# A change to a kernel

A Trainium2 kernel in raw Bass. Each change is traced through the code before it is run; then its result is given, and at the end why.

## The inputs

From the reference program:

~~~python
kernel_name = 'mk_flamingo_gated_d1_seqx_r4_0b10ec'
~~~

The reference program's inputs, by name, type and shape:

~~~text
x: float32 [32, 100, 512]
ctx_2048: float32 [32, 361, 512]
mask_BxS2_ff1: float32 [32, 361]
g_xattn: float32 [1]
g_ffn: float32 [1]
L0_xattn_Wq: float32 [512, 512]
L0_xattn_bq: float32 [512]
L0_xattn_Wk: float32 [512, 512]
L0_xattn_bk: float32 [512]
L0_xattn_Wv: float32 [512, 512]
L0_xattn_bv: float32 [512]
L0_xattn_Wqf: float32 [64, 32]
L0_xattn_Wkf: float32 [64, 32]
L0_xattn_Wo: float32 [512, 512]
L0_xattn_bo: float32 [512]
L0_ffn_w_norm: float32 [512]
L0_ffn_w_gv: float32 [4096, 512]
L0_ffn_w_out: float32 [512, 2048]
~~~

## The kernel

This version passes the check below. Parts that the changes do not touch are left out, as marked.

~~~python
from contextlib import ExitStack
import concourse.bass as bass
from concourse import mybir
F32 = mybir.dt.float32
F32R = mybir.dt.float32r
BF16 = mybir.dt.bfloat16
ALU = mybir.AluOpType
ACT = mybir.ActivationFunctionType
AX_X = mybir.AxisListType.X
P = 128
EPS = 1e-5
DEN_EPS = 1e-8
# ... lines 13 to 16 left out
def flamingo_gated_layer(nc, a, out):
    B, SQ, H = a["x"].shape
    SK = a["ctx_2048"].shape[1]
    FD, HD = a["L0_xattn_Wqf"].shape
    NH = H // HD
    KC = H // P
    HPC = P // HD
    NP = NH // 2
    TT = token_tiles(SK)
    NT = len(TT)
    GB = 4
    NG = B // GB
    GQ = GB * SQ
    SKE = SK + SK % 2
    VW = HD + 1
    F4 = HPC * FD
# ... lines 33 to 36 left out
    GVC, OUTC = 2 * HID * H // (P * WC), HID * H // (P * WC)
    NCH = GVC + OUTC
    SUM_GROUPS = 2
    SUM_PER_SLOT = NCH // (SUM_GROUPS * GB)
    GV_GROUPS = SUM_GROUPS + GVC // GB
    assert SUM_PER_SLOT * SUM_GROUPS * GB == NCH and GV_GROUPS + OUTC // GB == NG and HID == 2 * WC
# ... lines 43 to 50 left out
    def sem(name):
        return top.enter_context(nc.semaphore(name))
    with top:
# ... lines 54 to 57 left out
        gates = top.enter_context(nc.sbuf_tensor("gates", [P, 4], F32))
        with ExitStack() as mem:
            def sb(name, shape, dt=F32):
                return mem.enter_context(nc.sbuf_tensor(name, shape, dt))
            ident = sb("ident", [P, P])
            ones = sb("ones", [P, P])
# ... lines 64 to 67 left out
            bias_col = sb("bias_col", [P, 2, KC])
            bv_bc = sb("bv_bc", [P, H])
# ... lines 70 to 72 left out
            ctxT = [(sb(f"ctxT{i}_hi", [P, KC, SKE], F32R), sb(f"ctxT{i}_lo", [P, KC, SKE], F32R)) for i in range(2)]
            kT = (sb("kT_hi", [P, KC, SK], F32R), sb("kT_lo", [P, KC, SK], F32R))
            kmap = sb("kmap", [P, NT, NH * FD])
# ... lines 76 to 80 left out
            carried = sb("carried", [P, 2])
# ... lines 82 to 84 left out
            kvT = sb("kvT", [P, NP * FD])
            kvbd = sb("kvbd", [P, NP, P])
            attn_sb = sb("attn_sb", [P, 2, KC, SQ])
            recip = sb("recip", [P, 2, 2, SQ])
            mask_nat = recip[0:B].rearrange("p a b t -> p (a b t)")[:, 0:SK]
            fmap_nat = attn_sb[0:FD].rearrange("p a c t -> p (a c t)")[:, 0:2 * P].rearrange("p (i d) -> p i d", i=2)
            w_stage = sb("w_stage", [P, 2, WC])
            ternb = sb("ternb", [P, WC], BF16)
            w_tile = sb("w_tile", [P, 2, WC], BF16)
            abs_sum = sb("abs_sum", [P, NCH])
            bank = [mem.enter_context(nc.psum_tensor(f"bank{i}", [P, 512], F32)) for i in range(8)]
# ... lines 96 to 103 stand in the diff
            w_st = sem("w_st")
            ident_ok, zeros_ok, zeroed = sem("ident_ok"), sem("zeros_ok"), sem("zeroed")
            setup_t, setup_hi, setup_lo = sem("setup_t"), sem("setup_hi"), sem("setup_lo")
            ctx_t, x_t, kt_mm, qt_mm, v_mm, kmap_mm, qmap_mm, kv_mm, kvt_t, attn_mm = (sem(n) for n in (
                "ctx_t", "x_t", "kt_mm", "qt_mm", "v_mm", "kmap_mm", "qmap_mm", "kv_mm", "kvt_t", "attn_mm"))
            wsum_mm, w_t = sem("wsum_mm"), sem("w_t")
            ctx_hi, x_hi, kt_hi, qt_hi, qmap_ok, kv_top, kvbd_top = (sem(n) for n in (
                "ctx_hi", "x_hi", "kt_hi", "qt_hi", "qmap_ok", "kv_top", "kvbd_top"))
            den_ok, asum_ok, ternb_ok, w_ok, tanh_ok = (sem(n) for n in ("den_ok", "asum_ok", "ternb_ok", "w_ok", "tanh_ok"))
            ctx_lo, x_lo, kt_lo, qt_lo, v_ok, kmap_ok, kv_bot, kvbd_bot, attn_ok, ln_step, xhat_ok, recip_ok = (
                sem(n) for n in ("ctx_lo", "x_lo", "kt_lo", "qt_lo", "v_ok", "kmap_ok", "kv_bot", "kvbd_bot",
                                 "attn_ok", "ln_step", "xhat_ok", "recip_ok"))
            tern_step, wstat_step = sem("tern_step"), sem("wstat_step")
            mask_ok, rstd_ok = sem("mask_ok"), sem("rstd_ok")
# ... lines 118 to 123 left out
            T_RING = {"sum": t_ring(False), "gv": t_ring(True), "out": t_ring(True), "last": t_ring(True, last=True)}
# ... lines 125 to 130 left out
            assert not len(T_RING["sum"]) % 2 and not len(T_RING["gv"]) % 2 and not len(M_RING) % 4
            EMPTIED = {
                "ctx": lambda g, r, i: (ctx_lo, (g * GB + r) * NT + i + 1),
                "x": lambda g, r, i: (x_lo, g * GB + i + 1),
                "w": lambda g, r, i: (w_ok, (g - SUM_GROUPS) * GB + r + 1),
# ... lines 136 to 141 left out
            def t_bank(mode, job):
                if mode == "start":
                    return bank[T_BANKS[(job[2] + NT) % 2]]
                return bank[T_BANKS[T_RING[mode].index(job) % 2]]
            def m_bank(job):
                return bank[M_BANKS[M_RING.index(job) % 4]]
            def wait_emptied(pe, ring, nb, g, job):
# ... lines 149 to 152 left out
                elif not (isinstance(g, int) and g == 0):
                    kind, r, i = ring[n - nb]
                    pe.wait_ge(*EMPTIED[kind](g - 1, r, i))
            def groups(eng, group):
                for g in range(SUM_GROUPS):
                    group(g, "sum")
                yield
                with eng.Fori(SUM_GROUPS, GV_GROUPS) as g:
# ... lines 161 to 164 left out
            def w_chunk(n):
                return w_gv_rows[n] if n < GVC else w_out_rows[(n - GVC) // 2, (n - GVC) % 2]
            START = [("k", kmap[:].rearrange("p t f -> p (t f)"), wk_ld)]
            LATER = [("v", qmap[:].rearrange("p n t -> p (n t)"), wv_ld),
                     ("q", w_stage[:].rearrange("p n i -> p (n i)"), wq_ld)]
            OUT_W = [("o", w_stage[:].rearrange("p n i -> p (n i)"), wo_ld)]
            SMALL_JOBS = 3
            START_DONE = KC + SMALL_JOBS
# ... lines 173 to 182 stand in the diff
                dst = kvbd[rows, :, :].rearrange("p (h j q) e -> p q h j e", q=2, h=2)
                for q in range(2):
                    val, key = q * FD + u * HD, (1 - q) * FD + u * HD
                    for to, frm in ((val, src[:, q, :, :, 0:HD]),
                                    (key, src[:, q, :, :, HD:VW].to_broadcast((FD, 2, NP // 4, HD)))):
                        if u == 0:
                            last = nc.scalar.activation(dst[:, q, :, :, to:to + HD], frm, ACT.Copy)
                        else:
                            last = nc.vector.tensor_copy(dst[:, q, :, :, to:to + HD], frm)
                return last
            with nc.Block() as block:
                @block.sync
                def _(sp):
                    def load_ctx(g, r):
                        b = g * GB + r
                        if not (isinstance(g, int) and g == 0 and r < 2):
                            sp.wait_ge(ctx_t, (b - 1) * NT)
                        dst, src = ctx_nat[:, r % 2], ctx_dram[b]
                        full = NT - 1
                        sp.dma_start(dst[:, 0:full, :], src[0:full * P, :].rearrange("(j p) d -> p j d", p=P)
                                     ).then_inc(ctx_ld[r % 2], 16)
                        sp.dma_start(dst[0:TT[-1][1], full, :], src[full * P:SK, :]).then_inc(ctx_ld[r % 2], 16)
                    def load_x(g):
                        if not (isinstance(g, int) and g == 0):
                            sp.wait_ge(x_t, g * GB)
                        sp.dma_start(x_nat[0:SQ, :, :], x_dram[bass.ds(g * GB, GB)].rearrange("r p d -> p r d")
                                     ).then_inc(x_ld, 16)
                    def store_attn(g, r):
                        b = g * GB + r - 1
                        sp.wait_ge(attn_ok, 4 * b + 4)
                        sp.dma_start(attn_dram[:, :, bass.ds(b * SQ, SQ)].rearrange("c p t -> p c t"),
                                     attn_sb[:, (r - 1) % 2]).then_inc(attn_st[(r - 1) % 2], 16)
                    def load_w(g, mode, r):
                        if mode == "sum":
                            for i in range(SUM_PER_SLOT):
                                n = (g * GB + r) * SUM_PER_SLOT + i
                                if n >= 2:
                                    sp.wait_ge(asum_ok, n - 1)
                                else:
                                    sp.wait_ge(setup_lo, LATER_DONE)
                                sp.dma_start(w_stage[:, n % 2, :] if n >= GVC else
# ... lines 224 to 226 left out
                        q = (g - SUM_GROUPS) * GB + r
                        if mode == "gv":
                            if r < 2:
                                sp.wait_ge(setup_t, OUT_W_DONE)
                            sp.dma_start(w_stage[:, r % 2, :].rearrange("p (m i) -> p m i", i=H),
                                         w_gv_rows[bass.ds(q, 1)].rearrange("n p m i -> (n p) m i")).then_inc(w_ld[r % 2], 16)
                        else:
                            sp.dma_start(w_stage[:, r % 2, :],
                                         w_out_rows[bass.ds((g - GV_GROUPS) * 2 + r // 2, 1), r % 2].rearrange("n p i -> (n p) i")
                                         ).then_inc(w_ld[r % 2], 16)
                    def store_w(g, mode, r):
                        q = (g - SUM_GROUPS) * GB + r
                        sp.wait_ge(w_ok, q + 1)
                        if mode == "gv":
                            dst = wgv_dram[:, :, bass.ds(q * 2 * P, 2 * P)]
                            src = w_tile[:, r % 2, :].rearrange("p (k o) -> p k o", k=KC)
                        else:
                            k0 = (r % 2) * (WC // P)
                            dst = wout_dram[:, k0:k0 + WC // P, bass.ds(((g - GV_GROUPS) * 2 + r // 2) * P, P)]
                            src = w_tile[:, r % 2, :].rearrange("p (k o) -> p k o", o=P)
                        sp.dma_start(dst, src).then_inc(w_st, 16)
                    def load_weight(n, item):
# ... lines 249 to 255 stand in the diff
                    def group(g, mode):
                        first = isinstance(g, int) and g == 0
                        for r in range(GB):
                            load_w(g, mode, r)
                            if r < 2:
                                load_ctx(g, r + 2)
                            elif mode != "last":
                                load_ctx(g + 1, r - 2)
                            if r == 1 and mode != "last":
                                load_x(g + 1)
# ... lines 266 to 276 stand in the diff
                @block.gpsimd
                def _(pool):
                    pool.memset(ident[:], 1.0).then_inc(ident_ok, 1)
                    pool.wait_ge(ident_ok, 1)
                    pool.affine_select(out=ident[:], in_=ident[:], compare_op=ALU.is_equal, fill=0.0, base=0,
                                       pattern=[[-1, P]], channel_multiplier=1).then_inc(ident_ok, 1)
                    pool.wait_ge(ident_ok, 2)
                    pool.tensor_copy(identb[:], ident[:]).then_inc(ident_ok, 1)
                    pool.memset(ones[:], 1.0).then_inc(ident_ok, 1)
                    pool.memset(vones[:, :, :, HD:VW], 1.0).then_inc(zeroed, 1)
                    pool.memset(kvT[:], 0.0).then_inc(zeroed, 1)
                    pool.memset(kvbd[:], 0.0).then_inc(zeroed, 1)
                    pool.memset(minus_half[:], -0.5).then_inc(zeroed, 1)
                    pool.memset(carried[:], 0.0).then_inc(zeroed, 1)
                    def mask_column(g, r):
                        b = g * GB + r
                        if isinstance(g, int) and g == 0 and r == 0:
                            pool.wait_ge(setup_lo, START_DONE)
                        if not (isinstance(g, int) and g == 0 and r < 2):
# ... lines 296 to 301 left out
                                           ).then_inc(rstd_ok, 1)
                    pool.wait_ge(zeroed, 5 + 4 * (SKE - SK))
                    rstd(0)
                    def group(g, mode):
                        for r in range(GB):
                            mask_column(g, r)
                            if r == 2 and mode != "last":
                                rstd(g + 1)
                    for _ in groups(pool, group):
# ... lines 311 to 326 stand in the diff
                                act.wait_ge(setup_t, n + 1)
                                nc.scalar.activation(wT[w][0][:, :, m * P:(m + 1) * P],
                                                     setup_bank(n)[:].rearrange("p (c o) -> p c o", c=KC),
                                                     ACT.Copy).then_inc(setup_hi, 1)
                                n += 1
                    setup_weights(0, START)
                    act.wait_ge(zeros_ok, 4)
                    for n, w in enumerate("qk", KC):
                        act.wait_ge(setup_t, n + 1)
                        for h in range(HPC):
# ... lines 337 to 344 stand in the diff
                        if j == 0 and not (isinstance(g, int) and g == 0 and r < 2):
                            act.wait_ge(v_mm, (b - 1) * NT)
                        act.wait_ge(ctx_t, b * NT + j + 1)
                        nc.scalar.activation(ctxT[r % 2][0][:, :, t0:t0 + n],
                                             t_bank(mode, ("ctx", r, j))[:].rearrange("p (c t) -> p c t", c=KC)[:, :, 0:n],
                                             ACT.Copy).then_inc(ctx_hi, 1)
                    def kv_rows(b):
                        act.wait_ge(kv_mm, b + 1)
                        nc.scalar.activation(kvT[0:VW, :], bank[KV_BANK][0:VW, :], ACT.Copy).then_inc(kv_top, 1)
# ... lines 354 to 356 left out
                    def denominators(b):
                        for w in range(2):
                            act.wait_ge(attn_mm, 2 * b + w + 1)
                            if not (isinstance(b, int) and b == 0):
                                act.wait_ge(attn_ok, 4 * b - 2 + 2 * w)
                            src = bank[ATTN_BANKS[w]][:, 0:4 * SQ].rearrange("p (j q t) -> p q j t", q=2, t=SQ)
                            for q in range(2):
                                to, frm = slice(q * FD, (q + 1) * FD), slice((1 - q) * FD, (2 - q) * FD)
                                last = nc.scalar.activation(recip[to, w, :, :], src[frm, q, :, :], ACT.Copy, bias=DEN_EPS)
                            last.then_inc(den_ok, 1)
                    def weights(g, mode, r):
                        if mode == "sum":
                            for i in range(SUM_PER_SLOT):
                                n = (g * GB + r) * SUM_PER_SLOT + i
                                act.wait_ge(w_ld[n % 2], (n // 2 + 1) * 16)
                                if n:
                                    act.wait_ge(asum_ok, n)
                                nc.scalar.activation(ternb[:], w_stage[:, n % 2, :], ACT.Abs,
                                                     accum_out=abs_sum[:, n:n + 1]).then_inc(asum_ok, 1)
                            return
                        q = (g - SUM_GROUPS) * GB + r
                        act.wait_ge(tern_step, 2 * q + 2)
                        nc.scalar.activation(ternb[:], w_stage[:, r % 2, :], ACT.Copy, bias=-ROUND).then_inc(ternb_ok, 1)
                    def weights_back(g, mode, r):
                        q = (g - SUM_GROUPS) * GB + r
# ... lines 382 to 387 left out
                    def group(g, mode):
                        first = isinstance(g, int) and g == 0
                        for r in range(GB):
                            b = g * GB + r
                            for c in range(KC):
                                act.wait_ge(kt_mm, b * KC + c + 1)
                                nc.scalar.activation(kT[0][:, c, :], m_bank(("kt", r, c))[:, 0:SK], ACT.Identity,
                                                     bias=bias_col[:, 1, c:c + 1]).then_inc(kt_hi, 1)
# ... lines 396 to 408 left out
                            if mode != "sum":
                                weights_back(g, mode, r)
                            if r == 0:
                                for c in range(KC):
                                    act.wait_ge(qt_mm, g * KC + c + 1)
                                    nc.scalar.activation(qT[0][:, c, :], m_bank(("qt", 0, c))[:, 0:GQ], ACT.Identity,
                                                         bias=bias_col[:, 0, c:c + 1]).then_inc(qt_hi, 1)
                            if not (first and r == 0):
                                kv_blocks(b - 1)
                                denominators(b - 1)
                            if r == 0:
                                for p in range(NP):
                                    act.wait_ge(qmap_mm, g * NP + p + 1)
# ... lines 422 to 427 stand in the diff
                    kv_blocks(B - 1)
                    denominators(B - 1)
                @block.vector
                def _(dve):
                    for w in "qk":
                        for part in range(2):
                            nc.vector.memset(bd[w][part][:].bitcast(F32), 0.0).then_inc(zeros_ok, 1)
                    nc.vector.memset(maskT[:], 0.0).then_inc(zeros_ok, 1)
                    if SKE > SK:
                        for pair in ctxT:
                            for part in pair:
                                nc.vector.memset(part[:, :, SK:SKE].bitcast(F32), 0.0).then_inc(zeroed, 1)
                    def setup_weights(n, items):
                        for w, _, _ in items:
                            for m in range(KC):
                                dve.wait_ge(setup_hi, n + 1 if n < START_DONE else n)
                                hi, lo = (t[:, :, m * P:(m + 1) * P] for t in wT[w])
                                nc.vector.tensor_tensor(lo, setup_bank(n)[:].rearrange("p (c o) -> p c o", c=KC),
                                                        hi.bitcast(F32), ALU.subtract).then_inc(setup_lo, 1)
# ... lines 447 to 449 left out
                    for n, w in enumerate("qk", KC):
                        dve.wait_ge(setup_hi, n + 1)
                        for h in range(HPC):
                            at = (slice(h * HD, (h + 1) * HD), slice(h * FD, (h + 1) * FD))
                            last = nc.vector.tensor_tensor(bd[w][1][at], setup_bank(n)[at[0], 0:FD],
                                                           bd[w][0][at].bitcast(F32), ALU.subtract)
                        last.then_inc(setup_lo, 1)
                    n = START_DONE - 1
                    dve.wait_ge(setup_t, n + 1)
# ... lines 459 to 466 stand in the diff
                        dve.wait_ge(ctx_hi, b * NT + j + 1)
                        hi, lo = (t[:, :, t0:t0 + n] for t in ctxT[r % 2])
                        nc.vector.tensor_tensor(lo, t_bank(mode, ("ctx", r, j))[:].rearrange("p (c t) -> p c t", c=KC)[:, :, 0:n],
                                                hi.bitcast(F32), ALU.subtract).then_inc(ctx_lo, 1)
                    def carrier():
                        nc.vector.tensor_copy(carried[:, 1:2], carried[:, 0:1])
                    def layernorm(g):
                        base = g * (GB + 2)
                        dve.wait_ge(x_ld, (g + 1) * 16)
# ... lines 476 to 490 left out
                    def kv_rows(b):
                        dve.wait_ge(kv_mm, b + 1)
                        nc.vector.tensor_copy(kvT[FD:FD + VW, :], bank[KV_BANK][FD:FD + VW, :]).then_inc(kv_bot, 1)
# ... lines 494 to 496 left out
                    def attn_out(g, r):
                        b, par = g * GB + r - 1, (r - 1) % 2
                        if not (isinstance(g, int) and (g == 0 and r < 3)):
                            dve.wait_ge(attn_st[par], (g * (GB // 2) + (r - 1 - par) // 2) * 16)
                        for w in range(2):
# ... lines 502 to 504 left out
                            src = bank[ATTN_BANKS[w]][:, 0:4 * SQ].rearrange("p (j q t) -> p q j t", q=2, t=SQ)
                            for q in range(2):
                                rows = slice(q * FD, (q + 1) * FD)
                                nc.vector.tensor_tensor(attn_sb[rows, par, 2 * w:2 * w + 2, :], src[rows, q, :, :],
                                                        recip[rows, w, :, :], ALU.mult).then_inc(attn_ok, 1)
                    def ternary(g, mode, r):
                        q = (g - SUM_GROUPS) * GB + r
                        buf = w_stage[:, r % 2, :]
                        dve.wait_ge(w_ld[r % 2], (NCH // 2 + (g - SUM_GROUPS) * (GB // 2) + r // 2 + 1) * 16)
# ... lines 514 to 517 left out
                    def group(g, mode):
                        first = isinstance(g, int) and g == 0
                        for r in range(GB):
                            b = g * GB + r
                            for c in range(KC):
                                dve.wait_ge(kt_hi, b * KC + c + 1)
                                nc.vector.scalar_tensor_tensor(kT[1][:, c, :], m_bank(("kt", r, c))[:, 0:SK], bias_col[:, 1, c:c + 1],
# ... lines 525 to 535 left out
                            if mode != "sum":
                                ternary(g, mode, r)
                            for j, (t0, n) in enumerate(TT):
                                dve.wait_ge(v_mm, b * NT + j + 1)
                                nc.vector.tensor_tensor(vones[0:n, j, :, 0:HD], m_bank(("v", r, j))[0:n, :].rearrange("p (h e) -> p h e", e=HD),
                                                        bv_bc[0:n, :].rearrange("p (h e) -> p h e", e=HD), ALU.add
# ... lines 542 to 544 left out
                            if r == 0:
                                for c in range(KC):
                                    dve.wait_ge(qt_hi, g * KC + c + 1)
                                    nc.vector.scalar_tensor_tensor(qT[1][:, c, :], m_bank(("qt", 0, c))[:, 0:GQ], bias_col[:, 0, c:c + 1],
# ... lines 549 to 564 left out
                    def weight_statistics():
                        dve.wait_ge(wsum_mm, 1)
                        nc.vector.tensor_reduce(wstat[:, 0, 0:1], bank[KV_BANK][:, 0:GVC], AX_X, ALU.add).then_inc(wstat_step, 1)
                        nc.vector.tensor_reduce(wstat[:, 1, 0:1], bank[KV_BANK][:, GVC:NCH], AX_X, ALU.add).then_inc(wstat_step, 1)
                        dve.wait_ge(wstat_step, 2)
                        for n, count in enumerate((2 * HID * H, HID * H)):
                            nc.vector.tensor_scalar(wstat[:, n, 1:2], wstat[:, n, 0:1], 1.0 / count, EPS, ALU.mult, ALU.max
                                                    ).then_inc(wstat_step, 1)
                        dve.wait_ge(wstat_step, 4)
                        for n in range(2):
                            nc.vector.reciprocal(wstat[:, n, 2:3], wstat[:, n, 1:2]).then_inc(wstat_step, 1)
                            nc.vector.tensor_scalar(wstat[:, n, 3:4], wstat[:, n, 1:2], 1.0 / QB, None, ALU.mult).then_inc(wstat_step, 1)
                        dve.wait_ge(wstat_step, 8)
                        dve.wait_ge(tanh_ok, 1)
                        nc.vector.tensor_scalar(wstat[:, 1, 3:4], wstat[:, 1, 3:4], gates[:, 3:4], None, ALU.mult).then_inc(wstat_step, 1)
# ... lines 580 to 585 stand in the diff
                    kv_rows(B - 1)
                    kv_blocks(B - 1)
                    attn_out(NG, 0)
                @block.tensor
                def _(pe):
                    def split_matmul(out_, steps):
                        for k, ((lh, ll), (rh, rl)) in enumerate(steps):
                            nc.tensor.matmul(out_, lh, rh, start=(k == 0), stop=False)
                            nc.tensor.matmul(out_, lh, rl, start=False, stop=False)
                            last = nc.tensor.matmul(out_, ll, rh, start=False, stop=(k == len(steps) - 1))
                        return last
# ... lines 597 to 607 stand in the diff
                                                               w_nat(flat)[:, m, c * P:(c + 1) * P], ident[:])
                                last.then_inc(setup_t, 1)
                                n += 1
                    setup_weights(0, START)
                    pe.wait_ge(small_ld, 16 * SMALL_LOADS)
                    for i in range(2):
                        n = KC + i
                        pe.wait_ge(setup_lo, n - 1)
                        nc.tensor.transpose(setup_bank(n)[:, 0:FD], fmap_nat[:, i, :], ident[0:FD, 0:FD]
                                            ).then_inc(setup_t, 1)
                    n += 1
                    pe.wait_ge(setup_lo, n - 1)
                    for j, (t0, tn) in enumerate(TT):
                        last = nc.tensor.transpose(setup_bank(n)[0:tn, j * B:(j + 1) * B],
                                                   mask_nat[:, t0:t0 + tn], ident[0:B, 0:B])
                    last.then_inc(setup_t, 1)
                    def t_take(g, mode, job):
# ... lines 625 to 627 left out
                        elif T_RING[mode].index(job) >= 2:
                            wait_emptied(pe, T_RING[mode], 2, g, job)
                        elif not (isinstance(g, int) and g == 0):
# ... lines 631 to 652 left out
                    def transpose_w(g, mode, r):
                        q = (g - SUM_GROUPS) * GB + r
# ... lines 655 to 659 left out
                    def kv(b):
                        pe.wait_ge(kmap_ok, (b + 1) * 2 * NT)
                        pe.wait_ge(v_ok, (b + 1) * NT)
                        if not (isinstance(b, int) and b == 0):
                            pe.wait_ge(attn_ok, 4 * b - 2)
                        for h in range(NH):
                            u, s = divmod(h, NP)
                            for j, (t0, n) in enumerate(TT):
                                last = nc.tensor.matmul(bank[KV_BANK][u * FD:u * FD + VW, s * FD:(s + 1) * FD],
                                                        vones[0:n, j, h, :], kmap[0:n, j, h * FD:(h + 1) * FD],
                                                        start=(j == 0), stop=(j == NT - 1))
                        last.then_inc(kv_mm, 1)
                    def transpose_kv(b):
                        pe.wait_ge(kv_top, b + 1)
                        pe.wait_ge(kv_bot, b + 1)
                        if not (isinstance(b, int) and b == 0):
                            pe.wait_ge(attn_ok, 4 * b)
                        for j in range(NP // 2):
                            last = nc.tensor.transpose(bank[KVT_BANK][:, j * P:(j + 1) * P], kvT[:, j * P:(j + 1) * P], ident[:])
                        last.then_inc(kvt_t, 1)
                    def attend(b, r):
                        pe.wait_ge(kvbd_top, b + 1)
                        pe.wait_ge(kvbd_bot, b + 1)
                        for p in range(NP):
                            w, i = divmod(p, NP // 2)
                            last = nc.tensor.matmul(bank[ATTN_BANKS[w]][:, i * SQ:(i + 1) * SQ], kvbd[:, p, :],
# ... lines 686 to 688 left out
                    def keys(g, r, m):
                        cT = ctxT[r % 2]
                        split_matmul(m_take(g, ("kt", r, m))[:, 0:SKE],
# ... lines 692 to 706 left out
                    def group(g, mode):
                        first = isinstance(g, int) and g == 0
                        for r in range(GB):
# ... lines 710 to 715 left out
                            if first and r == 0:
                                setup_weights(START_DONE, LATER)
                                pe.wait_ge(setup_lo, LATER_DONE)
# ... lines 719 to 724 left out
                            if mode != "sum":
# ... lines 726 to 742 left out
                                pe.wait_ge(qt_lo, (g + 1) * KC)
                                for p in range(NP):
                                    c, s = divmod(p, 2)
                                    split_matmul(m_take(g, ("qmap", 0, p))[:, 0:GQ],
                                                 [(cut(bd["q"], slice(None), slice(s * P, (s + 1) * P)),
                                                   cut(qT, slice(None), c, slice(None)))]).then_inc(qmap_mm, 1)
                    for j in range(NT):
                        transpose_ctx(0, "start", 0, j)
# ... lines 751 to 761 stand in the diff
                    attend(B - 1, GB - 1)
        ffn(nc, a, top, x_rows, attn_dram, wgv_dram, wout_dram, woT, wstat, gates, identb, minus_half, out_rows)
def ffn(nc, a, top, x_rows, attn_dram, wgv_dram, wout_dram, woT, wstat, gates, identb, minus_half, out_rows):
    N, H = x_rows.shape
    HID = a["L0_ffn_w_out"].shape[1]
    KC, HC = H // P, HID // P
    NTILE = N // P
    JB = HID // 512
    UN = 4
    assert N % P == 0 and JB == 4
    def sem(name):
        return top.enter_context(nc.semaphore(name))
    with ExitStack() as mem:
        def sb(name, shape, dt=F32):
            return mem.enter_context(nc.sbuf_tensor(name, shape, dt))
        ones = sb("fones", [P, 1])
# ... lines 778 to 780 left out
        carried, pool_carried = sb("carried2", [P, 2]), sb("pool_carried", [P, 2])
# ... lines 782 to 799 left out
        bank = [mem.enter_context(nc.psum_tensor(f"fbank{i}", [P, 512], F32)) for i in range(8)]
        UT, WO, OUT, QT = 0, 1, 6, 7
        GV = ((2, 3), (4, 5))
        small_ld = sem("fsmall_ld")
        wgv_ld, wout_ld = [sem(f"wgv_ld{j}") for j in range(JB)], sem("wout_ld")
        const_ok = sem("const_ok")
        bo_ok = sem("bo_ok")
        tile_ld = [sem(f"tile_ld{i}") for i in range(2)]
        out_st = [sem(f"out_st{i}") for i in range(2)]
        wo_mm, h_t, gv_mm, u_t, out_mm = (sem(n) for n in ("wo_mm", "h_t", "gv_mm", "u_t", "out_mm"))
        at_hi, hT_ok, sg_ok, sq_ok, uq_ok, uT_ok = (sem(n) for n in ("at_hi", "hT_ok", "sg_ok", "sq_ok", "uq_ok", "uT_ok"))
        at_lo, ln, hq_ok, c1_ok, u_ok, um_step, us_ok, c2_ok, base_ok, o_ok = (sem(n) for n in (
            "at_lo", "ln", "hq_ok", "c1_ok", "u_ok", "um_step", "us_ok", "c2_ok", "base_ok", "o_ok"))
        xb_ok, pow_ok, uround_ok = (sem(n) for n in ("xb_ok", "pow_ok", "uround_ok"))
        LN_STEPS = 13
        def bf(b):
            return bank[b][:].bitcast(BF16)
# ... lines 817 to 825 left out
        def active(i, lag):
            return not isinstance(i, int) or 0 <= i - lag < NTILE
        def tile_loads(i, m):
            return (i - m) * 16 + ((m + 1) // 2 + 1) * 32
        with nc.Block() as block:
            @block.sync
            def _(sp):
                def load_tile(t, par):
                    sp.dma_start(attn_in[:, par], attn_dram[:, :, bass.ds(t * P, P)].rearrange("c p t -> p c t")
# ... lines 835 to 850 stand in the diff
                        sp.wait_ge(o_ok, t + 1)
                        sp.dma_start(out_rows[bass.ds(t * P, P), :], o_sb[:, (m - 3) % 2, :]).then_inc(out_st[(m - 3) % 2], 16)
                iterations(sp, emit)
                for p in range(2):
                    sp.wait_ge(out_st[p], 16 * ((NTILE + 1 - p) // 2))
            @block.gpsimd
            def _(pool):
                pool.memset(ones[:], 1.0).then_inc(const_ok, 1)
                pool.memset(pool_carried[:], 0.0).then_inc(const_ok, 1)
                pool.wait_ge(const_ok, 2)
                def take_in(i, m):
                    if isinstance(i, int) and i == -1:
                        pool.wait_ge(bo_ok, 1)
                    pool.wait_ge(at_hi, i + 2)
                    pool.tensor_tensor(aT[1][:], attn_in[:, (m + 1) % 2], aT[0][:].bitcast(F32), ALU.subtract
                                       ).then_inc(at_lo, 1)
                    pool.tensor_tensor(xb[:], x_in[:, (m + 1) % 2, :], bo_bc[:], ALU.add).then_inc(xb_ok, 1)
                take_in(-1, -1)
                def emit(i, m):
                    if active(i, 2):
                        t = i - 2
                        pool.wait_ge(us_ok, t + 1)
                        if not (isinstance(i, int) and i == 2):
# ... lines 874 to 879 left out
                    if active(i, 0):
# ... lines 881 to 884 left out
                    if active(i, -1):
# ... lines 886 to 888 left out
            def _(act):
                act.dma_start(bo_bc[:], a["L0_xattn_bo"].partition_broadcast(P)).then_inc(small_ld, 16)
                act.dma_start(wn_bc[:], a["L0_ffn_w_norm"].partition_broadcast(P)).then_inc(small_ld, 16)
                def take_in(i, m):
                    act.wait_ge(tile_ld[(m + 1) % 2], tile_loads(i, m))
                    if not (isinstance(i, int) and i == -1):
# ... lines 895 to 897 left out
                def emit(i, m):
                    if active(i, 1):
# ... lines 900 to 902 left out
                    if active(i, 2):
                        t = i - 2
                        for w in range(2):
                            half = slice(w * HID // 2, (w + 1) * HID // 2)
                            act.wait_ge(uround_ok, 2 * t + w + 1)
                            if not (isinstance(i, int) and i == 2):
                                act.wait_ge(u_t, 2 * t)
                            nc.scalar.activation(uq[:, half], uround[:, half], ACT.Copy, bias=-ROUND).then_inc(uq_ok, 1)
                    def silu(j):
# ... lines 912 to 915 left out
                        if not (isinstance(i, int) and i == 1 and j < 2):
                            act.wait_ge(u_ok, t * JB + j - 1)
                        nc.scalar.activation(sg[:, j % 2, :], bank[GV[j % 2][1]][:], ACT.Silu,
                                             scale=c1[:, (m - 1) % UN:(m - 1) % UN + 1]).then_inc(sg_ok, 1)
                    if active(i, 1):
                        silu(0)
                    if active(i, 0):
                        act.wait_ge(ln, i * LN_STEPS + 5)
                        nc.scalar.activation(hround[:], y[:], ACT.Square, accum_out=rs[:, 1, 2:3]).then_inc(sq_ok, 1)
                    if active(i, -1):
                        take_in(i, m)
                    if active(i, 1):
                        silu(1)
                    def uT_half(w):
                        t = i - 2
                        if w == 0 and not (isinstance(i, int) and i == 2):
# ... lines 932 to 935 left out
                    if active(i, 2):
                        uT_half(0)
                    if active(i, 1):
                        silu(2)
                    if active(i, 2):
                        uT_half(1)
                    if active(i, 1):
# ... lines 943 to 945 left out
            def _(dve):
                dve.wait_ge(small_ld, 32)
                nc.vector.tensor_scalar(bo_bc[:], bo_bc[:], gates[:, 2:3], None, ALU.mult).then_inc(bo_ok, 1)
                def carrier():
                    nc.vector.tensor_copy(carried[:, 1:2], ones[:, 0:1])
                def emit(i, m):
                    def products(j):
                        t = i - 1
                        dve.wait_ge(sg_ok, t * JB + j + 1)
                        if not (isinstance(i, int) and i == 1) and j == 0:
                            dve.wait_ge(uround_ok, 2 * t)
                        cols = slice(j * 512, (j + 1) * 512)
                        nc.vector.scalar_tensor_tensor(u[:, cols], bank[GV[j % 2][0]][:], c1[:, (m - 1) % UN:(m - 1) % UN + 1],
# ... lines 959 to 968 left out
                    if active(i, 3):
                        t = i - 3
                        dve.wait_ge(out_mm, t + 1)
                        if not (isinstance(i, int) and i < 5):
                            dve.wait_ge(out_st[(m - 3) % 2], ((t - (t % 2)) // 2) * 16 if isinstance(i, int)
                                        else (i - m) * 8 + ((m - 3) // 2) * 16)
                        nc.vector.scalar_tensor_tensor(o_sb[:, (m - 3) % 2, :], bank[OUT][:], c2[:, (m - 3) % UN:(m - 3) % UN + 1],
                                                       base[:, (m - 3) % UN, :], ALU.mult, ALU.add).then_inc(o_ok, 1)
                    if active(i, 0):
                        dve.wait_ge(wo_mm, i + 1)
                        dve.wait_ge(xb_ok, i + 1)
                        link(nc.vector.scalar_tensor_tensor(x1[:], bank[WO][:], gates[:, 2:3], xb[:], ALU.mult, ALU.add))
# ... lines 981 to 986 left out
                    if active(i, 1):
                        products(0)
                    if active(i, 0):
                        dve.wait_ge(sq_ok, i + 1)
                        link(nc.vector.tensor_scalar(rs[:, 1, 0:1], rs[:, 1, 2:3], 1.0 / H, EPS, ALU.mult, ALU.add), False)
                        nc.vector.scalar_tensor_tensor(base[:, m % UN, :], y[:], gates[:, 3:4], x1[:], ALU.mult, ALU.add
                                                       ).then_inc(base_ok, 1)
                    if active(i, 1):
                        products(1)
                    if active(i, 0):
# ... lines 997 to 999 left out
                    if active(i, 1):
                        products(2)
                    if active(i, 0):
# ... lines 1003 to 1009 left out
                        if not (isinstance(i, int) and i == 0):
                            dve.wait_ge(h_t, i)
                        link(nc.vector.tensor_scalar(hq[:], hround[:], ROUND, None, ALU.subtract), False)
                    if active(i, 1):
                        t = i - 1
                        products(3)
                        if not (isinstance(i, int) and i == 1):
# ... lines 1017 to 1030 left out
            def _(pe):
                def emit(i, m):
                    if active(i, 3):
                        t = i - 3
                        pe.wait_ge(uT_ok, 2 * t + 2)
                        if isinstance(i, int) and i == 3:
                            pe.wait_ge(wout_ld, 16)
                        if not (isinstance(i, int) and i == 3):
                            pe.wait_ge(o_ok, t)
# ... lines 1040 to 1050 stand in the diff
                            pe.wait_ge(ln, (i - 1) * LN_STEPS + 1)
                        for c in range(KC):
                            nc.tensor.matmul(bank[WO][:], aT[0][:, c, :], woT[0][:, c, :], start=(c == 0), stop=False)
# ... lines 1054 to 1059 stand in the diff
                            pe.wait_ge(wgv_ld[j], 32)
                        if not (isinstance(i, int) and i == 1 and j < 2):
                            pe.wait_ge(u_ok, t * JB + j - 1)
                        for w in range(2):
                            for c in range(KC):
                                last = nc.tensor.matmul(bank[GV[j % 2][w]][:], hT[:, c, :],
                                                        wgvT[:, c, w * HID + j * 512:w * HID + (j + 1) * 512],
                                                        start=(c == 0), stop=(c == KC - 1))
                        last.then_inc(gv_mm, 1)
                    if active(i, 1):
# ... lines 1070 to 1072 left out
                    if active(i, 2):
                        t = i - 2
                        if active(i, 1):
                            pe.wait_ge(hT_ok, i)
                        if not (isinstance(i, int) and i == 2):
                            pe.wait_ge(uT_ok, 2 * t)
                        for w, b in enumerate((QT, UT)):
# ... lines 1080 to 1084 left out
                    if active(i, 1):
# ... lines 1086 to 1088 left out
_INS = ["x", "ctx_2048", "mask_BxS2_ff1", "g_xattn", "g_ffn", "L0_xattn_Wq", "L0_xattn_bq", "L0_xattn_Wk", "L0_xattn_bk",
        "L0_xattn_Wv", "L0_xattn_bv", "L0_xattn_Wqf", "L0_xattn_Wkf", "L0_xattn_Wo", "L0_xattn_bo", "L0_ffn_w_norm",
# ... lines 1091 to 1106 left out
~~~

## The check

Each version is built for the chip and then run in the instruction-level simulator with its race detector on. The run must end, and the outputs must be finite and agree with the reference within bounds. A version can fail by a data race, a semaphore race, a deadlock, NaN or inf, wrong values, a read of memory that it has not written, or a refusal by the build. The simulator fills memory that was never written with NaN and refuses most reads of bytes that still belong to an earlier tile.

## Change 1, to the kernel above

~~~diff
--- before.py
+++ after.py
@@ -96,8 +96,8 @@
             T_BANKS, M_BANKS = (0, 1), (2, 3, 4, 5)
             KV_BANK, KVT_BANK = 6, 7
             ATTN_BANKS = (6, 7)
-            small_ld, wq_ld, wk_ld, wv_ld, wo_ld, x_ld = (sem(n) for n in (
-                "small_ld", "wq_ld", "wk_ld", "wv_ld", "wo_ld", "x_ld"))
+            small_ld, bv_ld, wq_ld, wk_ld, wv_ld, wo_ld, x_ld = (sem(n) for n in (
+                "small_ld", "bv_ld", "wq_ld", "wk_ld", "wv_ld", "wo_ld", "x_ld"))
             ctx_ld = [sem(f"ctx_ld{i}") for i in range(2)]
             attn_st = [sem(f"attn_st{i}") for i in range(2)]
             w_ld = [sem(f"w_ld{i}") for i in range(2)]
@@ -173,10 +173,12 @@
             LATER_DONE = START_DONE + 2 * KC
             OUT_W_DONE = LATER_DONE + KC
             def setup_bank(n):
+                if n >= LATER_DONE:
+                    return bank[(*T_BANKS, KVT_BANK, T_BANKS[0])[n - LATER_DONE]]
                 return bank[(KV_BANK, KVT_BANK)[n % 2]]
             def w_nat(flat):
                 return flat[:, 0:KC * H].rearrange("p (m i) -> p m i", m=KC)
-            SMALL_LOADS = 1 + 2 * HPC + 2 + 1 + 2
+            SMALL_LOADS, BV_LOADS = 5, 3
             def block_diagonal(eng, u):
                 rows = slice(u * FD, (u + 1) * FD)
                 src = bank[KVT_BANK][rows, :].rearrange("p (j q h e) -> p q h j e", q=2, h=2, e=FD)
@@ -249,7 +251,17 @@
                         sp.dma_start(w_nat(item[1]), a[n].rearrange("(m p) i -> p m i", p=P)).then_inc(item[2], 16)
                     load_weight("L0_xattn_Wk", START[0])
                     load_ctx(0, 0)
+                    for i, n in enumerate(("L0_xattn_Wqf", "L0_xattn_Wkf")):
+                        sp.dma_start(fmap_nat[:, i, :].rearrange("f (h d) -> f h d", h=HPC),
+                                     a[n].rearrange("f (o d) -> f o d", o=1).to_broadcast((FD, HPC, HD))).then_inc(small_ld, 16)
+                    sp.dma_start(mask_nat, a["mask_BxS2_ff1"]).then_inc(small_ld, 16)
+                    for i, n in enumerate(("L0_xattn_bq", "L0_xattn_bk")):
+                        sp.dma_start(bias_col[:, i, :], a[n].rearrange("(c p) -> p c", p=P),
+                                     allow_slow_non_contiguous=True).then_inc(small_ld, 16)
                     load_x(0)
+                    sp.dma_start(bv_bc[:], a["L0_xattn_bv"].partition_broadcast(P)).then_inc(bv_ld, 16)
+                    sp.dma_start(gates[:, 0:1], a["g_xattn"].partition_broadcast(P)).then_inc(bv_ld, 16)
+                    sp.dma_start(gates[:, 1:2], a["g_ffn"].partition_broadcast(P)).then_inc(bv_ld, 16)
                     load_weight("L0_xattn_Wv", LATER[0])
                     load_weight("L0_xattn_Wq", LATER[1])
                     load_ctx(0, 1)
@@ -266,11 +278,13 @@
                             if mode != "sum":
                                 store_w(g, mode, r)
                                 sp.wait_ge(w_st, ((g - SUM_GROUPS) * GB + r + 1) * 16)
+                            if mode == "sum" and g == SUM_GROUPS - 1 and r == GB - 1:
+                                sp.wait_ge(asum_ok, NCH)
+                                load_weight("L0_xattn_Wo", OUT_W[0])
                             if not (first and r == 0):
                                 store_attn(g, r)
                     for _ in groups(sp, group):
-                        sp.wait_ge(asum_ok, NCH)
-                        load_weight("L0_xattn_Wo", OUT_W[0])
+                        pass
                     store_attn(NG, 0)
                     for i in range(2):
                         sp.wait_ge(attn_st[i], 16 * B // 2)
@@ -311,16 +325,6 @@
                         pass
                 @block.scalar
                 def _(act):
-                    act.dma_start(mask_nat, a["mask_BxS2_ff1"]).then_inc(small_ld, 16)
-                    for i, n in enumerate(("L0_xattn_Wqf", "L0_xattn_Wkf")):
-                        for h in range(HPC):
-                            act.dma_start(fmap_nat[:, i, h * HD:(h + 1) * HD], a[n]).then_inc(small_ld, 16)
-                    for i, n in enumerate(("L0_xattn_bq", "L0_xattn_bk")):
-                        act.dma_start(bias_col[:, i, :], a[n].rearrange("(c p) -> p c", p=P),
-                                      allow_slow_non_contiguous=True).then_inc(small_ld, 16)
-                    act.dma_start(bv_bc[:], a["L0_xattn_bv"].partition_broadcast(P)).then_inc(small_ld, 16)
-                    act.dma_start(gates[:, 0:1], a["g_xattn"].partition_broadcast(P)).then_inc(small_ld, 16)
-                    act.dma_start(gates[:, 1:2], a["g_ffn"].partition_broadcast(P)).then_inc(small_ld, 16)
                     def setup_weights(n, items):
                         for w, _, _ in items:
                             for m in range(KC):
@@ -337,8 +341,6 @@
                             last = nc.scalar.activation(bd[w][0][h * HD:(h + 1) * HD, h * FD:(h + 1) * FD],
                                                         setup_bank(n)[h * HD:(h + 1) * HD, 0:FD], ACT.Copy)
                         last.then_inc(setup_hi, 1)
-                    act.wait_ge(small_ld, 16 * SMALL_LOADS)
-                    nc.scalar.activation(gates[:, 2:4], gates[:, 0:2], ACT.Tanh).then_inc(tanh_ok, 1)
                     def hi_ctx(g, mode, r, j):
                         b = g * GB + r
                         t0, n = TT[j]
@@ -422,6 +424,8 @@
                                     nc.scalar.activation(qmap[:, p, :], m_bank(("qmap", 0, p))[:, 0:GQ], ACT.Relu).then_inc(qmap_ok, 1)
                     for j in range(NT):
                         hi_ctx(0, "start", 0, j)
+                    act.wait_ge(bv_ld, 16 * BV_LOADS)
+                    nc.scalar.activation(gates[:, 2:4], gates[:, 0:2], ACT.Tanh).then_inc(tanh_ok, 1)
                     for _ in groups(act, group):
                         setup_weights(LATER_DONE, OUT_W)
                     kv_rows(B - 1)
@@ -459,8 +463,6 @@
                     src = setup_bank(n)[:, 0:NT * B].rearrange("p (j b) -> p j b", j=NT)
                     nc.vector.tensor_copy(maskT[:, 0:NT - 1, :], src[:, 0:NT - 1, :])
                     nc.vector.tensor_copy(maskT[0:TT[-1][1], NT - 1, :], src[0:TT[-1][1], NT - 1, :]).then_inc(setup_lo, 1)
-                    dve.wait_ge(small_ld, 16 * SMALL_LOADS)
-                    dve.wait_ge(zeroed, 5 + 4 * (SKE - SK))
                     def lo_ctx(g, mode, r, j):
                         b = g * GB + r
                         t0, n = TT[j]
@@ -580,6 +582,8 @@
                     for j in range(NT):
                         lo_ctx(0, "start", 0, j)
                     layernorm(0)
+                    dve.wait_ge(bv_ld, 16 * BV_LOADS)
+                    dve.wait_ge(zeroed, 5 + 4 * (SKE - SK))
                     for _ in groups(dve, group):
                         setup_weights(LATER_DONE, OUT_W)
                         weight_statistics()
@@ -597,11 +601,19 @@
                     def cut(pair, *at):
                         return tuple(t[at] for t in pair)
                     pe.wait_ge(ident_ok, 4)
+                    def weight_sums():
+                        pe.wait_ge(asum_ok, NCH)
+                        nc.tensor.matmul(bank[KV_BANK][:, 0:NCH], ones[:], abs_sum[:], start=True, stop=True).then_inc(wsum_mm, 1)
                     def setup_weights(n, items):
                         for w, flat, loaded in items:
                             pe.wait_ge(loaded, 16)
                             for m in range(KC):
-                                if n >= 2:
+                                if n == LATER_DONE + 2:
+                                    pe.wait_ge(attn_ok, 4 * (SUM_GROUPS * GB - 1))
+                                elif n == LATER_DONE + 3:
+                                    weight_sums()
+                                    pe.wait_ge(setup_lo, n - 2)
+                                elif 2 <= n < LATER_DONE:
                                     pe.wait_ge(setup_lo, n - 1)
                                 for c in range(KC):
                                     last = nc.tensor.transpose(setup_bank(n)[:, c * P:(c + 1) * P],
@@ -751,11 +763,8 @@
                     pe.wait_ge(setup_lo, START_DONE)
                     pe.wait_ge(zeroed, 5 + 4 * (SKE - SK))
                     for _ in groups(pe, group):
-                        pe.wait_ge(attn_ok, 4 * (SUM_GROUPS * GB - 1))
                         setup_weights(LATER_DONE, OUT_W)
-                        pe.wait_ge(asum_ok, NCH)
                         pe.wait_ge(setup_lo, OUT_W_DONE)
-                        nc.tensor.matmul(bank[KV_BANK][:, 0:NCH], ones[:], abs_sum[:], start=True, stop=True).then_inc(wsum_mm, 1)
                         pe.wait_ge(wstat_step, 2)
                     kv(B - 1)
                     transpose_kv(B - 1)
@@ -835,16 +844,16 @@
                                  ).then_inc(tile_ld[par], 16)
                     sp.dma_start(x_in[:, par, :], x_rows[bass.ds(t * P, P), :]).then_inc(tile_ld[par], 16)
                 load_tile(0, 0)
+                load_tile(1, 1)
                 for j in range(JB):
                     for w in range(2):
                         cols = slice(w * HID + j * 512, w * HID + (j + 1) * 512)
                         sp.dma_start(wgvT[:, :, cols], wgv_dram[:, :, cols]).then_inc(wgv_ld[j], 16)
                 sp.dma_start(woutT[:], wout_dram).then_inc(wout_ld, 16)
                 def emit(i, m):
-                    if active(i, -1):
-                        if not (isinstance(i, int) and i == 0):
-                            sp.wait_ge(at_lo, i)
-                            sp.wait_ge(xb_ok, i)
+                    if active(i, -1) and not (isinstance(i, int) and i == 0):
+                        sp.wait_ge(at_lo, i)
+                        sp.wait_ge(xb_ok, i)
                         load_tile(i + 1, (m + 1) % 2)
                     if active(i, 3):
                         t = i - 3
@@ -1040,11 +1049,14 @@
                         for k in range(HC):
                             last = nc.tensor.matmul(bank[OUT][:], uT[:, k, :], woutT[:, k, :], start=(k == 0), stop=(k == HC - 1))
                         last.then_inc(out_mm, 1)
-                    if active(i, 1):
+                    def transpose_h():
                         pe.wait_ge(ln, i * LN_STEPS)
                         for c in range(KC):
                             last = nc.tensor.transpose(bf(QT)[:, c * P:(c + 1) * P], hq[:, c * P:(c + 1) * P], identb[:])
                         last.then_inc(h_t, 1)
+                    filling = isinstance(i, int) and i == 1
+                    if active(i, 1) and not filling:
+                        transpose_h()
                     if active(i, 0):
                         pe.wait_ge(at_lo, i + 1)
                         if not (isinstance(i, int) and i == 0):
@@ -1054,6 +1066,8 @@
                             nc.tensor.matmul(bank[WO][:], aT[0][:, c, :], woT[1][:, c, :], start=False, stop=False)
                             last = nc.tensor.matmul(bank[WO][:], aT[1][:, c, :], woT[0][:, c, :], start=False, stop=(c == KC - 1))
                         last.then_inc(wo_mm, 1)
+                    if filling:
+                        transpose_h()
                     def gate_value(j):
                         t = i - 1
                         if isinstance(i, int) and i == 1:
~~~

### Trace

1. Hunks in order.
 - New semaphore `bv_ld`.
 - `setup_bank` sends n = 15..18 to banks 0, 1, 7, 0; `SMALL_LOADS` becomes 5 and `BV_LOADS` 3.
 - SP now issues the small loads (`fmap_nat`, `mask_nat`, `bias_col`, `bv_bc`, `gates`), with one broadcast DMA per feature map.
 - SP's load of Wo moves into the last sum slot.
 - ACT loses its DMAs and its `small_ld` wait; its Tanh moves behind the start `hi_ctx`.
 - DVE loses its `small_ld` wait; its `zeroed` wait moves behind `lo_ctx` and `layernorm(0)`.
 - PE gets new waits for n ≥ 15, and the weight sum moves before n = 18.
 - FFN: `load_tile(1, 1)` is issued earlier, and `transpose_h` follows the Wo matmuls at i = 1.

2. Sizes. A filled bank gives KC·P = 512, so H = 512 and KC = 4. `kvT` of NP·FD = 512 with two halves of FD in P gives FD = 64, HD = 32, NP = 8 and HPC = 4. START_DONE = 7, LATER_DONE = 15, OUT_W_DONE = 19. With WC = 1024, NCH = 16 + 8 = 24, three chunks in each of eight sum slots.

3. Small-load counts. Two maps, one mask and two biases make five DMAs, so `small_ld` ends at 80 = 16·5, the value PE awaits. `bv_bc` and two gates make `bv_ld` 48 = 16·3. Both waits ask for the full total, which the Trainium skill's DMA page requires before the data counts as landed. The broadcast source is (64, 1, 32) expanded to (64, 4, 32); the destination `f (h d)` has the same shape, and a DMA source may repeat elements.

4. Does `bias_col` lose its ordering on ACT and DVE? PE waits for `small_ld` 80 before the transpose for n = 4. ACT then does `act.wait_ge(setup_t, n + 1)` with n = 4, so it follows all five loads. DVE waits for `setup_hi` 5, which ACT raises after that. `bv_bc` and `gates` are covered by `bv_ld` on ACT and DVE before their groups, and the weight statistics also wait for `tanh_ok`.

5. SP and Wo. In slot (g=1, r=3) SP waits for `asum_ok` 24 before `store_attn(1, 3)`. Could this stop ACT? The withheld store is batch 6. DVE's `attn_out` for batch 6 needs an earlier store of the same parity, batch 4, already issued. No cycle appears in the printed lines. The last reads of `w_stage` are the 24 Abs activations, so the overwrite is ordered.

6. Counts for n = 15..18. `setup_t` stands at 4 + 2 + 1 + 8 = 15 beforehand and `setup_hi` at 14; ACT waits for 16 at n = 15 and DVE for `setup_hi` 15, both reachable. For n = 17, bank 7 is guarded by `attn_ok` 28, batches 0 to 6. The weight sum in bank 6 follows that wait. At n = 18 PE waits for `setup_lo` 16, meaning job 15 in bank 0 has been read out. PE then waits for `setup_lo` 19 and `wstat_step` 2 before the groups go on.

7. Banks 0 and 1 at n = 15 and 16. PE waits only for `wo_ld`. Were the last ctx transposes of the sum ring read out by DVE? `wo_ld` implies ACT's last Abs, not DVE's subtract. PE's `attend` waits for `kvbd_bot`, which would cover it if DVE runs `lo_ctx` earlier in that slot. The calls in the slot are left out on both engines, so this stays a possible conflict and not a shown one.

8. The moved `zeroed` wait. Before the change DVE ran `dve.wait_ge(zeroed, 5 + 4 * (SKE - SK))` ahead of `layernorm(0)`; now `layernorm(0)` comes first. The fifth Pool increment belongs to `pool.memset(carried[:], 0.0)`. On DVE, `carrier()` is `tensor_copy(carried[:, 1:2], carried[:, 0:1])`: it reads one column that Pool writes and overwrites the other. `carrier` is defined immediately before `layernorm`.

9. Does another wait order that memset before DVE's first `carrier`? `ident_ok` reaches 4 at the memset of `ones`, before `carried`, so PE's `ident_ok` wait does not cover it. `lo_ctx` follows `ctx_hi`, `ctx_t` and PE, but PE takes its `zeroed` wait only after the start transposes. `x_ld` comes from SP, which never waits for Pool here. `bv_ld` comes later and also lacks Pool.

10. One path remains: Pool waits for `zeroed` before `rstd(0)`, which increments `rstd_ok`. A carrier placed behind a wait for `rstd_ok` would be covered. `rstd` needs statistics from DVE, and those are dependent DVE steps counted by `ln_step`; a spacer copy between such steps would run before `rstd_ok`. The body of `layernorm` is left out, so the place of the call is inferred. If it precedes `rstd_ok`, Pool's write and DVE's read and write of `carried` have no order; an early memset in time does not create one.

11. FFN. `load_tile(1, 1)` fills fresh buffers under `tile_ld[1]`, and emit(0) no longer issues it, so each tile is loaded once. At i = 1 the Wo matmuls use bank 1 and `transpose_h` bank 7. DVE's write of the next `hq` waits for `h_t` 1, after tile 1's `wo_mm`, which PE now issues first. This closes without a cycle.

12. Forecast. The load counts, setup counts and FFN order hold. Two accesses lost visible ordering: `carried` inside `layernorm(0)`, and T-banks 0 and 1 at n = 15 and 16. The first is met earliest and stands on a removed wait with no printed replacement except a possible `rstd_ok`. A data race on `carried` is the likeliest first failure, with doubt left by the unseen body.

Verdict before the run: it fails with a data race (chance of passing: 36 in 100).

### Result

The version failed with a data race.

~~~text
RaceCondition: Single-core race (core 0)
READ(carried) without proper synchronization with prior op WRITE(carried) which is Pool instruction #14, but this READ is only synchronized with Pool instructions through #9.
Prior Instruction I-445 :  PL Memset out=[dt.float32@carried_set:[[2, 128], [1, 2]]] mode=Const constant=0  update:S[zeroed]++1
Current Instruction I-1691 : DVE TensorCopy wait:S[ln_step]>=4 out=[dt.float32@carried_set+1:[[2, 128], [1, 1]]] in=[dt.float32@carried_set:[[2, 128], [1, 1]]] 
~~~

## Trying a fix

Steps 8 to 10 found this fault. The Pool `carried` memset, instruction #14, is unordered before the DVE TensorCopy waiting for `ln_step` 4; DVE is synchronized with Pool only through #9. The `zeroed` wait must precede `layernorm(0)`, while the `bv_ld` wait can stay behind it.

~~~diff
--- before.py
+++ after.py
@@ -582,7 +582,7 @@
                     for j in range(NT):
                         lo_ctx(0, "start", 0, j)
+                    dve.wait_ge(zeroed, 5 + 4 * (SKE - SK))
                     layernorm(0)
                     dve.wait_ge(bv_ld, 16 * BV_LOADS)
-                    dve.wait_ge(zeroed, 5 + 4 * (SKE - SK))
                     for _ in groups(dve, group):
                         setup_weights(LATER_DONE, OUT_W)
~~~

The full `zeroed` count includes the `carried` memset, so both accesses of the carrier follow it. Pool raises its five before `rstd(0)`, and DVE raises its own share before this wait, so no cycle arises. The main remaining risk is reuse of banks 0 and 1 at n = 15 and 16, whose last DVE reads rest on left-out calls; that ordering is likely present. Chance of passing: 80 in 100.

The patched version passed the check.

The run confirms that the moved wait closes the race and brings no deadlock; the patched version was not run on a chip. The patch cures the fault with the wait the code already had. It gives up only the start of `layernorm(0)` ahead of Pool's memsets; the `bv_ld` wait stays late. The forecast's remark on banks 0 and 1 guessed at left-out calls. No hunk was tested alone.

## Why change 1 failed

The deciding rule comes from the message and the code: an access needs a wait chain that covers another engine's earlier write to the same bytes. The Trainium skill also says that engines are unsynchronized and meet only through semaphores. In the kernel before the change, the same `zeroed` wait stood ahead of every DVE carrier.

On a chip the harm is likely nil (not run): the copy only moves column 0 to column 1, no printed line uses column 1 afterwards, and some lines are left out.

The trace in hindsight. The forecast was right, and for the right cause. Steps 8 to 10 decided it. Step 1's "new waits for n ≥ 15" is loose, since jobs 15 and 16 get none and the wait for `attn_ok` 28 is moved, not new. Step 12 says that banks 0 and 1 lost an ordering; before the change jobs 15 and 16 used banks 7 and 6, so that use of banks 0 and 1 is new. It also calls the `zeroed` wait removed, where it was moved. Step 10 inferred where `carrier()` is called, since the body of `layernorm` is left out; the message settles that. Step 7, banks 0 and 1 at n = 15 and 16, rested on left-out lines. The patched version keeps those banks and waits unchanged, so its pass clears that doubt for the checker and settles nothing for a chip.

To carry over. When a wait is moved later on an engine's queue, list every earlier access that it covered and every access now in front of it, spacer copies inside helpers included. Where two of them conflict on the same bytes, look for another wait chain that orders them.
